# A change to a kernel

A Trainium2 kernel in raw Bass. Each change is traced through the code before it is run; then its result is given, and at the end why.

## The inputs

From the reference program:

~~~python
kernel_name = 'mk_xattn_seq_d4_seqx_r8_5f1086'
~~~

The reference program's inputs, by name, type and shape:

~~~text
x: float32 [32, 64, 256]
ctx_2048: float32 [32, 64, 256]
mask_BxS2_bf1: bool [32, 64]
L0_xattn_ln1_w: float32 [256]
L0_xattn_ln1_b: float32 [256]
L0_xattn_ln2_w: float32 [256]
L0_xattn_ln2_b: float32 [256]
L0_xattn_maa_x: float32 [256]
L0_xattn_maa_w1: float32 [256, 160]
L0_xattn_maa_w2: float32 [5, 32, 256]
L0_xattn_maa_stack: float32 [5, 256]
L0_xattn_time_decay: float32 [256]
L0_xattn_decay_w1: float32 [256, 64]
L0_xattn_decay_w2: float32 [64, 256]
L0_xattn_faaaa: float32 [32, 8]
L0_xattn_Wr: float32 [256, 256]
L0_xattn_Wk: float32 [256, 256]
L0_xattn_Wv: float32 [256, 256]
L0_xattn_Wg: float32 [256, 256]
L0_xattn_Wo: float32 [256, 256]
L0_xattn_gn_w: float32 [256]
L0_xattn_gn_b: float32 [256]
L0_xattn_ffn_maa_k: float32 [256]
L0_xattn_ffn_maa_r: float32 [256]
L0_xattn_ffn_Wk: float32 [256, 256]
L0_xattn_ffn_Wr: float32 [256, 256]
L0_xattn_ffn_Wv: float32 [256, 256]
L1_xattn_Wq: float32 [256, 256]
L1_xattn_Wk: float32 [256, 256]
L1_xattn_Wv: float32 [256, 256]
L1_xattn_Wo: float32 [256, 256]
L1_xattn_ln_gamma: float32 [256]
L1_xattn_ln_beta: float32 [256]
L1_xattn_gate: float32 [1]
L2_xattn_Wn: float32 [64, 64]
L2_xattn_bn: float32 [64]
L2_xattn_Wm: float32 [64, 64]
L2_xattn_bm: float32 [64]
L2_xattn_Wl: float32 [64, 64]
L2_xattn_bl: float32 [64]
L2_xattn_Wo: float32 [64, 64]
L2_xattn_bo: float32 [64]
L3_xattn_ln1_scale: float32 [256]
L3_xattn_ln1_offset: float32 [256]
L3_xattn_wq1: float32 [256, 2048]
L3_xattn_bq1: float32 [2048]
L3_xattn_wk1: float32 [256, 2048]
L3_xattn_bk1: float32 [2048]
L3_xattn_wv1: float32 [256, 2048]
L3_xattn_bv1: float32 [2048]
L3_xattn_wo1: float32 [2048, 256]
L3_xattn_bo1: float32 [256]
L3_xattn_bias_k1: float32 [1, 1, 16, 128]
L3_xattn_bias_v1: float32 [1, 1, 16, 128]
L3_xattn_ln2_scale: float32 [256]
L3_xattn_ln2_offset: float32 [256]
L3_xattn_wq2: float32 [256, 2048]
L3_xattn_bq2: float32 [2048]
L3_xattn_wk2: float32 [256, 2048]
L3_xattn_bk2: float32 [2048]
L3_xattn_wv2: float32 [256, 2048]
L3_xattn_bv2: float32 [2048]
L3_xattn_wo2: float32 [2048, 256]
L3_xattn_bo2: float32 [256]
L3_xattn_bias_k2: float32 [1, 1, 16, 128]
L3_xattn_bias_v2: float32 [1, 1, 16, 128]
L3_xattn_ln_mlp_scale: float32 [256]
L3_xattn_ln_mlp_offset: float32 [256]
L3_xattn_w_fc1: float32 [256, 1024]
L3_xattn_b_fc1: float32 [1024]
L3_xattn_w_fc2: float32 [1024, 256]
L3_xattn_b_fc2: float32 [256]
~~~

## The kernel

This version passes the check below. Parts that the changes do not touch are left out, as marked.

~~~python
from contextlib import ExitStack
import numpy as np
import concourse.bass as bass
from concourse import mybir
F32 = mybir.dt.float32
F32R = mybir.dt.float32r
U8 = mybir.dt.uint8
ACT = mybir.ActivationFunctionType
ALU = mybir.AluOpType
AX = mybir.AxisListType.X
P = 128
B, L, E = 32, 64, 256
C = E // P
NT = B * L // P
GB = 8
GT = GB * L
GJ = GT // P
GROUPS = B // GB
MB = 4
MT = MB * L
MJ = MT // P
TURNS = B // MB
S = 8
# ... lines 24 to 29 left out
K3 = 128
F3 = 1024
FT = F3 // P
WP = 2 * 3 * C * K3 + 2 * E
# ... lines 34 to 58 left out
class Steps:
    def __init__(self, semaphore, names):
        self.sem, self.names, self.next = semaphore, names, 0
    def one(self, name):
        assert self.names[self.next % len(self.names)] == name, (name, self.names[self.next % len(self.names)])
        self.next += 1
        return 1
    def at(self, turn, name):
        return turn * len(self.names) + self.names.index(name) + 1
def program(nc, x, ctx, mask, cols, sq, maa_w1, maa_w2, dec_w1, dec_w2, sel, blocks, w2l, rows3,
# ... lines 69 to 74 left out
    with ExitStack() as whole:
        def alloc(stack):
            return lambda name, shape, dt=F32: stack.enter_context(nc.sbuf_tensor(name, shape, dt))
        def sem(name):
            return whole.enter_context(nc.semaphore(name))
        keep = alloc(whole)
        ps = whole.enter_context(nc.psum_tensor("ps", [P, 8, BANK], F32))
        xres = keep("xres", [P, NT, E])
        ctx_hi = keep("ctx_hi", [P, C, B * L], F32R)
        ctx_lo = keep("ctx_lo", [P, C, B * L], F32R)
        col = keep("col", [P, NCOL])
        eye = keep("eye", [P, P])
        eps = keep("eps", [P, 1])
        brow = keep("brow", [P, 3, E])
        xres_mv = keep("xres_mv", [P, NT, 2])
        wraw = keep("wraw", [P, WP])
# ... lines 91 to 95 left out
def mixers(nc, whole, alloc, sem, ps, k):
    xres, xres_mv, ctx_hi, ctx_lo, col, eye, eps, vec = (
        k[n] for n in ("xres", "xres_mv", "ctx_hi", "ctx_lo", "col", "eye", "eps", "vec"))
    with ExitStack() as stack:
        sb = alloc(stack)
# ... lines 101 to 112 left out
        mv = sb("mv", [P, MJ, 2])
        sd = sb("sd", [P, MJ])
        rs = sb("rs", [P, MJ])
        xn = sb("xn", [P, MJ, E])
# ... lines 117 to 123 left out
        kT = sb("kT", [P, C, MT])
# ... lines 125 to 152 left out
        probs = sb("probs", [P, 4, C * MT])
# ... lines 154 to 161 left out
        ROWS = 4 * C * MB
# ... lines 163 to 207 left out
        def weave(eng, name, part_a, part_b):
            def turn(g, with_a, with_b):
# ... lines 210 to 254 left out
        def _(pe):
# ... lines 256 to 273 left out
            def collect(g, d):
                pe.wait_ge(GA.sem, GA.at(g, f"read {d}"))
                for c in HALVES:
                    last = mm(chan(3)[:, c, :], sel[:, 1, d, :], pr[:, d % 2, c, :], d == 0 and c == 0, d == S - 1,
                              skip_group_check=True)
# ... lines 279 to 287 left out
                pe.wait_ge(VA.sem, VA.at(g, "xn"))
# ... lines 289 to 324 left out
                pe.wait_ge(AA.sem, AA.at(g, "kT"))
# ... lines 326 to 347 left out
                pe.wait_ge(VA.sem, VA.at(g, "att"))
# ... lines 349 to 372 left out
            def part_b(g):
# ... lines 374 to 392 left out
                for i in range(2):
# ... lines 394 to 397 left out
                    for c in HALVES:
                        for b in range(MB):
                            for r in (2 * i, 2 * i + 1):
                                rows, o, at = slice(32 * r, 32 * r + 32), L * (b % 2), (c * MJ + b // 2) * P
# ... lines 402 to 438 left out
                for j in range(MJ):
# ... lines 440 to 442 left out
                    for o in range(2):
                        rows = slice(o * L, (o + 1) * L)
# ... lines 445 to 473 left out
        def _(act):
# ... lines 475 to 481 left out
                act.activation(sd[:], mv[:, :, 1], ACT.Sqrt, bias=eps[:]).then_inc(AA.sem, AA.one("sd"))
# ... lines 483 to 495 left out
                act.copy(kT[:], chan(2)).then_inc(AA.sem, AA.one("kT"))
# ... lines 497 to 530 left out
            def part_b(g):
                yield "in"
                act.wait_ge(VB.sem, VB.at(g, "mv"))
                act.activation(sdb[:, 0, :], mvb[:, 0, :, 1], ACT.Sqrt, bias=eps[:]).then_inc(AB.sem, AB.one("sd"))
# ... lines 535 to 549 left out
                for e in range(2):
                    half = slice(e * L, (e + 1) * L)
# ... lines 552 to 557 left out
                for i in range(2):
                    yield f"scores {i}"
                    act.wait_ge(VB.sem, VB.at(g, f"less {i}"))
                    rows = probs[:, 2 * i:2 * i + 2]
# ... lines 562 to 601 left out
        def _(ve):
# ... lines 603 to 606 left out
            def stats(stat, mean_var, src):
                for j in range(MJ):
                    ve.bn_stats(stat[:, j, :], src[:, j, :])
                ve.drain()
                for j in range(MJ):
                    last = ve.bn_aggr(mean_var[:, j, :], stat[:, j, :])
                return last
            def normalise(dst, src, mean_var, dev, inv):
                ve.reciprocal(inv, dev)
                ve.drain()
                for j in range(MJ):
                    last = ve.tensor_scalar(dst[:, j, :], src[:, j, :], mean_var[:, j, 0:1], inv[:, j:j + 1],
                                            ALU.subtract, ALU.mult)
                return last
# ... lines 621 to 635 left out
                ve.wait_ge(AA.sem, AA.at(g, "sd"))
                normalise(xn, xin, mv, sd[:], rs[:]).then_inc(VA.sem, VA.one("xn"))
# ... lines 638 to 678 left out
                ve.tensor_tensor(th[:], chan(3), sx[:], ALU.add).then_inc(VA.sem, VA.one("att"))
# ... lines 680 to 713 left out
            def part_b(g):
                yield "in"
                ve.wait_ge(cb_in, g * 16 + 16)
                stats(stb, mvb[:, 0], cinb).then_inc(VB.sem, VB.one("mv"))
                ve.wait_ge(AB.sem, AB.at(g, "sd"))
                normalise(cn, cinb, mvb[:, 0], sdb[:, 0, :], rsb[:, 0]).then_inc(VB.sem, VB.one("cn"))
                rows = [slice(i * ROWS // 2, (i + 1) * ROWS // 2) for i in range(2)]
# ... lines 721 to 746 left out
                ve.drain()
                stats(stb, mvb[:, 1], x3).then_inc(VB.sem, VB.one("mv 2"))
                yield "norm2"
                ve.wait_ge(AB.sem, AB.at(g, "sd 2"))
                normalise(xnb, x3, mvb[:, 1], sdb[:, 1, :], rsb[:, 1]).then_inc(VB.sem, VB.one("xn 2"))
                for j in range(MJ):
# ... lines 753 to 756 left out
                    ve.drain()
                    ve.tensor_scalar(red2[:, 0, at], red2[:, 2, at], -1.0, None, ALU.mult).then_inc(VB.sem, VB.one(f"neg2 {j}"))
                for j in range(MJ):
# ... lines 760 to 763 left out
                    ve.drain()
                    rows = p2[:, j, :].rearrange("p (n e) -> p n e", e=E)
# ... lines 766 to 771 left out
                ve.drain()
                for j in range(MJ):
                    ve.bn_stats(stx[:, j, :], xres[:, bass.ds(g * MJ + j, 1), :])
                ve.drain()
                for j in range(MJ):
                    ve.bn_aggr(mvx[:, j, :], stx[:, j, :])
                ve.drain()
# ... lines 779 to 785 left out
            ve.drain()
        @block.gpsimd
        def _(gp):
            def first(g, d):
# ... lines 790 to 792 left out
                gp.tensor_copy(kv[:, d % 2, :, :, 0:1], s0[:, :, bass.ds(g * MB, MB), d:d + 1]).then_inc(GA.sem, GA.one(f"first {d}"))
            def part_a(g):
                yield "lora out"
                for i in range(MIX_G):
                    gp.wait_ge(VA.sem, VA.at(g, f"mixp {i}"))
                    gp.tensor_tensor(seq2(mix[:, i]), seq2(mix[:, i]), xs[:, :, :, 1:], ALU.add).then_inc(GA.sem, GA.one(f"mix {i}"))
                yield "r"
                gp.wait_ge(AA.sem, AA.at(g, "v hi"))
                gp.tensor_tensor(v_lo[:], vT[:].rearrange("p c t -> p (c t)"), v_hi[:].bitcast(F32), ALU.subtract)\
                    .then_inc(GA.sem, GA.one("v lo"))
                for d in D:
# ... lines 804 to 813 left out
                    gp.tensor_tensor(pr[:, d % 2], rT[:], sc[:, d % 2], ALU.mult).then_inc(GA.sem, GA.one(f"read {d}"))
# ... lines 815 to 819 left out
                for hi, lo, source in pieces:
                    last = gp.tensor_copy(hi, source)
                last.then_inc(GA.sem, GA.one("ctx hi"))
                gp.drain()
                for hi, lo, source in pieces:
                    last = gp.tensor_tensor(lo, source, hi.bitcast(F32), ALU.subtract)
                last.then_inc(GA.sem, GA.one("ctx lo"))
            def part_b(g):
# ... lines 828 to 830 left out
                gp.tensor_scalar(mbias[:], masku[:].unsqueeze(2).broadcast_to([P, MJ, 2, L]), 1.0, 3e38, ALU.subtract, ALU.mult)
                gp.drain()
                gp.tensor_scalar(mbias[:], mbias[:], 10.0, None, ALU.mult).then_inc(GB_.sem, GB_.one("mask"))
# ... lines 834 to 837 left out
def attention_mlp(nc, whole, alloc, sem, ps, k):
    xres, ctx_hi, ctx_lo, col, eye, eps, brow, vec, mv, wraw, vrow = (k[n] for n in (
        "xres", "ctx_hi", "ctx_lo", "col", "eye", "eps", "brow", "vec", "xres_mv", "wraw", "vrow"))
    with ExitStack() as stack:
        sb = alloc(stack)
        h_hi = sb("h_hi", [P, C, B * L], F32R)
        h_lo = sb("h_lo", [P, C, B * L], F32R)
        xn = sb("xn3", [P, NT, E])
        v = sb("v3", [P, 2, GJ, 2 * K3])
        st = sb("st3", [P, NT, 6])
        sd = sb("sd3", [P, NT])
        rs = sb("rs3", [P, NT])
        WQ, WK, WV, WO = 0, 2 * C * K3, 4 * C * K3, 6 * C * K3
# ... lines 851 to 864 stand in the diff
        f1_lo = sb("f1_lo", [P, C, F3], F32R)
# ... lines 866 to 905 stand in the diff
            def pair(at):
                sp.wait_ge(s["w_ready"], at)
                sp.dma_start(wraw[:], k["w3"][bass.ds(at, 1)]).then_inc(s["w_loaded"], 16)
# ... lines 909 to 915 stand in the diff
            for g in range(GROUPS):
                sp.wait_ge(s["fc2_added"], g + 1)
                sp.dma_start(k["ot"][:, g * GJ:(g + 1) * GJ, :], xres[:, g * GJ:(g + 1) * GJ, :]).then_inc(s["stored"], 16)
            sp.wait_ge(s["stored"], 16 * GROUPS)
        @block.gpsimd
        def _(gp):
            def pair(par, n, first=False):
                if first and n == 0:
                    gp.wait_ge(s["first_hi_made"], 1)
# ... lines 925 to 931 stand in the diff
                gp.drain()
                gp.tensor_tensor(w_lo[:, par, :], wraw[:], w_hi[:, par, :].bitcast(F32), ALU.subtract)\
                    .then_inc(s["w_ready"], 1)
            pair(0, 0, True)
            pair(1, 1, True)
            with gp.Fori(1, PAIRS) as i:
                for par in range(2):
                    pair(par, i * 2 + par, False)
            gp.wait_ge(s["f_loaded"], 32)
            gp.tensor_copy(f1_hi[:], f1raw[:])
            gp.tensor_copy(f2_hi[:], f2raw[:])
            gp.drain()
            gp.tensor_tensor(f1_lo[:], f1raw[:], f1_hi[:].bitcast(F32), ALU.subtract)
            gp.tensor_tensor(f2_lo[:], f2raw[:], f2_hi[:].bitcast(F32), ALU.subtract).then_inc(s["f_ready"], 1)
        @block.tensor
        def _(pe):
            def products(out, terms, halves):
                every = [(a(c), b(c)) for c in range(halves) for a, b in terms]
# ... lines 950 to 1142 stand in the diff
                for j in range(g * GJ, (g + 1) * GJ):
# ... lines 1144 to 1239 stand in the diff
    return w.reshape(-1, P, w.shape[-1]).transpose(1, 0, 2)
def kernel(**a):
    import concourse.bacc as bacc
    from concourse.bass_utils import run_bass_kernel_spmd
    a = {n: np.asarray(v) for n, v in a.items()}
    l0, l1, l2, l3 = ({n[len(p):]: v for n, v in a.items() if n.startswith(p)}
                      for p in ("L0_xattn_", "L1_xattn_", "L2_xattn_", "L3_xattn_"))
    f32 = np.float32
    vectors = {n: l0[n] for n in ("ln1_w", "ln1_b", "ln2_w", "ln2_b", "maa_x", "time_decay", "gn_w", "gn_b",
# ... lines 1249 to 1254 left out
    for at in ("1", "2"):
        columns += [l3[n + at].reshape(H3, K3).T for n in ("bq", "bk", "bias_k", "bias_v")]
    columns.append(l3["b_fc1"].reshape(FT, P).T)
    columns += [np.tile(l2[n], 2).reshape(P, 1) for n in ("bn", "bm", "bl", "bo")]
    even = (np.arange(P) // D1 % 2 == 0).astype(f32)
    columns += [even.reshape(P, 1), 1 - even.reshape(P, 1), np.broadcast_to(l1["gate"].reshape(1, 1), (P, 1))]
# ... lines 1261 to 1265 left out
    head = n[:, None] // S == n[None, :] // S
    spread = np.stack([head & (n[:, None] % S == d) for d in range(S)], axis=1).astype(f32)
    sel = np.stack([spread, spread.transpose(2, 1, 0)], axis=1)
    blocks = np.stack([head.astype(f32), head.astype(f32) / f32(S)], axis=1)
# ... lines 1270 to 1274 left out
    for at in ("1", "2"):
# ... lines 1276 to 1298 left out
~~~

## The check

Each version is built for the chip and then run in the instruction-level simulator with its race detector on. The run must end, and the outputs must be finite and agree with the reference within bounds. A version can fail by a data race, a semaphore race, a deadlock, NaN or inf, wrong values, a read of memory that it has not written, or a refusal by the build. The simulator fills memory that was never written with NaN and refuses most reads of bytes that still belong to an earlier tile.

## Change 1, to the kernel above

~~~diff
--- before.py
+++ after.py
@@ -851,14 +851,15 @@
         w_hi = sb("w_hi", [P, 2, WP], F32R)
         w_lo = sb("w_lo", [P, 2, WP], F32R)
         vb = sb("vb", [P, 2, 2 * K3])
-        qT = sb("qT", [P, GT])
+        qT = sb("qT", [P, 2, GT])
+        ge = qT
         kT = sb("k3T", [P, 2, GB, L + 1])
-        e = sb("e3", [P, GJ, L + 1])
-        probs = sb("probs3", [P, GJ, L])
-        r3 = sb("r3", [P, 3, GJ])
-        pT = sb("pT", [P, 2, P])
-        c_hi = sb("c_hi", [P, GT], F32R)
-        c_lo = sb("c_lo", [P, GT], F32R)
+        e = sb("e3", [P, 2 * GJ, L + 1])
+        probs = sb("probs3", [P, 2 * GJ, L])
+        r3 = sb("r3", [P, 3, 2 * GJ])
+        pT = sb("pT", [P, 2, 2, P])
+        c_hi = sb("c_hi", [P, 2, GT], F32R)
+        c_lo = sb("c_lo", [P, 2, GT], F32R)
         f1raw = xn[:, 0:NT // 2, :].rearrange("p j e -> p (j e)").rearrange("p (c f) -> p c f", c=C)
         f2raw = xn[:, NT // 2:, :]
         f1_hi = sb("f1_hi", [P, C, F3], F32R)
@@ -866,40 +867,49 @@
         f2_hi = sb("f2_hi", [P, FT, E], F32R)
         f2_lo = sb("f2_lo", [P, FT, E], F32R)
         hb = sb("hb", [P, 2, 4, 2])
-        ge = sb("ge", [P, 2, GT])
         g_hi = ctx_hi[:, 0, 0:2 * GT].rearrange("p (n t) -> p n t", n=2)
         g_lo = ctx_lo[:, 0, 0:2 * GT].rearrange("p (n t) -> p n t", n=2)
         PAIRS = H3 // 2
-        PSLOTS = 2 * GROUPS
         ITER = PAIRS // 2
-        SLOTS = 2 * PSLOTS
-        UNITS = ITER * SLOTS
-        BQ, BK, BV, BS, BC, BO = 0, 1, 2, 3, 4, 6
-        SW = L + 2
+        UNITS = 2 * GROUPS
+        ALL = ITER * UNITS
+        BA, BB, BS, BC, BO = 0, 1, 2, 4, 6
+        SW = 2 * L
         s = {n: sem(n) for n in """stats_made first_hi_made w_loaded w_ready f_loaded f_ready
             q_made q_read k_made k_read v_made v_read scores_made less_made exp_made probs_made
             probs_turned pT_read ctx_made ctx_hi_made ctx_lo_made out_made out_added
+            turned sd_made hT_made xn_made split_made
             fc1_made gelu_made gelu_split fc2_made fc2_added stored""".split()}
-        LP = Steps(sem("norm_tensor_steps"), [f"turned {g}" for g in range(GROUPS)])
-        LA = Steps(sem("norm_scalar_steps"), [f"sd {g}" for g in range(GROUPS)] + [f"hT {g}" for g in range(GROUPS)])
-        LV = Steps(sem("norm_vector_steps"), ["xn 0", "xn 1", "xn 2", "split 0", "xn 3", "split 1", "split 2", "split 3"])
+        HEADS = range(2)
         def tiles(g):
             return slice(g * GJ, (g + 1) * GJ)
         def turned(g):
             return xn[:, tiles(g), :].rearrange("p j e -> p (j e)").rearrange("p (c t) -> p c t", c=C)
         def parts(j):
-            return j % SLOTS // PSLOTS, j % PSLOTS // 2, j % 2
+            return j % UNITS // GROUPS, j % GROUPS
+        def upto(t, g):
+            return t * GROUPS + g + 1
         def unit(att, i, j):
-            return i * SLOTS + (att * UNITS + j + 1)
-        def added(att, i, j):
-            return i * (SLOTS // 2) + (att * (UNITS // 2) + (j + 1) // 2)
-        def turns(eng, slots):
-            slots(0, True, False)
+            return i * UNITS + (att * ALL + j + 1)
+        def head(att, i, j, hd):
+            return i * 2 * UNITS + (att * 2 * ALL + 2 * j + hd + 1)
+        def turns(eng, units):
+            units(0, True, False)
             with eng.Fori(1, ITER - 1) as i:
-                slots(i, False, False)
-            slots(ITER - 1, False, True)
+                units(i, False, False)
+            units(ITER - 1, False, True)
         def passes(a_hi, a_lo, b_hi, b_lo):
             return ((a_hi, b_hi), (a_hi, b_lo), (a_lo, b_hi))
+        def norm_of(att, j, peeled, last):
+            if peeled and j + 1 < GROUPS:
+                return att, j + 1
+            return (att + 1, 0) if last and j == UNITS - 1 else None
+        def stats_of(att, j, peeled, last):
+            if last and j >= UNITS - 2:
+                return att + 1, j - (UNITS - 2)
+            return (att, j + 2) if peeled and att and j < 2 else None
+        LAST = (1, ITER - 1, UNITS - 1)
+        BEFORE = (1, ITER - 1, UNITS - 2)
         block = stack.enter_context(nc.Block())
         @block.sync
         def _(sp):
@@ -909,7 +919,7 @@
                 sp.dma_start(vrow[:], k["vrows"][bass.ds(at, 1)].partition_broadcast(P)).then_inc(s["w_loaded"], 16)
             with sp.Fori(1, 2 * PAIRS - 1) as n:
                 pair(n)
-            sp.wait_ge(LV.sem, LV.at(1, f"split {GROUPS - 1}"))
+            sp.wait_ge(s["split_made"], upto(1, GROUPS - 1))
             sp.dma_start(f1raw, k["fc1"]).then_inc(s["f_loaded"], 16)
             sp.dma_start(f2raw, k["fc2"]).then_inc(s["f_loaded"], 16)
             pair(2 * PAIRS - 1)
@@ -925,7 +935,7 @@
                 else:
                     gp.wait_ge(s["w_loaded"], n * 32)
                     if not first:
-                        gp.wait_ge(s["out_made"], n * PSLOTS - PSLOTS)
+                        gp.wait_ge(s["out_made"], n * GROUPS - GROUPS)
                     gp.nop(nofuse=True)
                     gp.tensor_copy(w_hi[:, par, :], wraw[:])
                 gp.tensor_tensor(vb[:, par, :], vrow[:, 0, :], vrow[:, 1, :], ALU.subtract)
@@ -950,193 +960,245 @@
                 for n, (a, b) in enumerate(every):
                     last = pe.matmul(out, a, b, start=n == 0, stop=n == len(every) - 1)
                 return last
-            def norm(t, g):
-                pe.wait_ge(LV.sem, LV.at(t, f"xn {g}"))
+            def norm(t, g, bank=BS):
+                pe.wait_ge(s["xn_made"], upto(t, g))
                 for c in range(C):
                     for j in range(GJ):
-                        last = pe.transpose(ps[:, 2 * g + c, j * P:(j + 1) * P], xn[:, g * GJ + j, c * P:(c + 1) * P], eye[:])
-                last.then_inc(LP.sem, LP.one(f"turned {g}"))
+                        last = pe.transpose(ps[:, bank + c, j * P:(j + 1) * P], xn[:, g * GJ + j, c * P:(c + 1) * P], eye[:])
+                last.then_inc(s["turned"], 1)
+            def turn_probs(att, i, j, bank):
+                pe.wait_ge(s["probs_made"], unit(att, i, j))
+                for n in range(2 * C):
+                    last = pe.transpose(ps[:, bank, n * P:(n + 1) * P], probs[:, 2 * n:2 * n + 2, :], eye[:])
+                last.then_inc(s["probs_turned"], 1)
+            def heads_out(att, i, j):
+                pp, g = parts(j)
+                for hd in HEADS:
+                    for n in range(GJ):
+                        for half in range(2):
+                            rows = slice(half * L, (half + 1) * L)
+                            for w in range(2):
+                                at = hd * K3 + w * L
+                                last = pe.matmul(ps[w * L:(w + 1) * L, BC + half, (hd * GJ + n) * L:(hd * GJ + n + 1) * L],
+                                                 v[rows, g % 2, n, at:at + L], pT[rows, hd, n // 2, n % 2 * L:(n % 2 + 1) * L],
+                                                 start=True, stop=True)
+                last.then_inc(s["ctx_made"], 1)
+            def project_out(att, i, j, first=False):
+                pp, g = parts(j)
+                pe.wait_ge(s["ctx_lo_made"], unit(att, i, j))
+                if not first:
+                    pe.wait_ge(s["out_added"], unit(att, i, j - 1))
+                for t in range(GJ):
+                    at = (t % 2 * 2 + t // 2) * P
+                    for hd in HEADS:
+                        for n, (a, b) in enumerate(passes(c_hi, c_lo, w_hi, w_lo)):
+                            last = pe.matmul(ps[:, BO + t // 2, (t % 2) * E:(t % 2 + 1) * E], a[:, hd, at:at + P],
+                                             b[:, pp, WO + hd * E:WO + (hd + 1) * E], start=hd == 0 and n == 0 and t % 2 == 0,
+                                             stop=hd == 1 and n == 2, skip_group_check=True)
+                last.then_inc(s["out_made"], 1)
             def attention(att):
                 def acts(part, g, width=GT, at=0):
                     return lambda c: part[:, c, g * GT + at:g * GT + at + width]
-                def turn_probs(i, j):
-                    pe.wait_ge(s["probs_made"], unit(att, i, j))
-                    for p in range(2):
-                        last = pe.transpose(ps[:, BQ, p * P:(p + 1) * P], probs[:, 2 * p:2 * p + 2, :], eye[:])
-                    last.then_inc(s["probs_turned"], 1)
-                def heads_out(i, j):
-                    pp, g, hd = parts(j)
-                    pe.wait_ge(s["pT_read"], unit(att, i, j))
-                    pe.wait_ge(s["v_read"], unit(att, i, j + 1 - hd))
-                    for n in range(GJ):
-                        for half in range(2):
-                            rows = slice(half * L, (half + 1) * L)
-                            last = pe.matmul(ps[:, BC + half, n * L:(n + 1) * L], v[rows, g % 2, n, hd * K3:(hd + 1) * K3],
-                                             pT[rows, n // 2, n % 2 * L:(n % 2 + 1) * L], start=True, stop=True)
-                    last.then_inc(s["ctx_made"], 1)
-                def project_out(i, j, first):
-                    pp, g, hd = parts(j)
-                    pe.wait_ge(s["ctx_lo_made"], unit(att, i, j))
-                    if hd == 0 and not first:
-                        pe.wait_ge(s["out_added"], added(att, i, j - 1))
-                    for t in range(GJ):
-                        at = (t % 2 * 2 + t // 2) * P
-                        for n, (a, b) in enumerate(passes(c_hi, c_lo, w_hi, w_lo)):
-                            last = pe.matmul(ps[:, BO + t // 2, (t % 2) * E:(t % 2 + 1) * E], a[:, at:at + P],
-                                             b[:, pp, WO + hd * E:WO + (hd + 1) * E], start=hd == 0 and n == 0 and t % 2 == 0,
-                                             stop=hd == 1 and n == 2, skip_group_check=True)
-                    last.then_inc(s["out_made"], 1)
-                def slots(i, peeled, last_turn):
-                    for j in range(SLOTS):
-                        pp, g, hd = parts(j)
+                def units(i, peeled, last):
+                    for j in range(UNITS):
+                        pp, g = parts(j)
+                        first = peeled and att == 0 and j == 0
                         def weights(part, at, width=K3):
                             return lambda c: part[:, pp, at + c * width:at + (c + 1) * width]
-                        before = not (peeled and j == 0)
-                        if j % PSLOTS == 0:
+                        def queries(hd):
+                            products(ps[:, BA, :], [(weights(a, WQ + hd * C * K3), acts(b, g))
+                                                    for a, b in passes(w_hi, w_lo, h_hi, h_lo)], C).then_inc(s["q_made"], 1)
+                        def keys(hd):
+                            products(ps[:, BB, :], [(weights(a, WK + hd * C * K3), acts(b, g))
+                                                    for a, b in passes(w_hi, w_lo, ctx_hi, ctx_lo)], C).then_inc(s["k_made"], 1)
+                        def values(half, bank):
+                            for t in range(2):
+                                done = products(ps[:, bank, t * 2 * K3:(t + 1) * 2 * K3],
+                                                [(acts(a, g, P, (2 * half + t) * P), weights(b, WV, 2 * K3))
+                                                 for a, b in passes(ctx_hi, ctx_lo, w_hi, w_lo)], C)
+                            done.then_inc(s["v_made"], 1)
+                        if g == 0:
                             pe.wait_ge(s["w_ready"], i * 2 + (att * PAIRS + pp + 1))
-                        if peeled and pp == 0 and hd == 0:
-                            pe.wait_ge(LV.sem, LV.at(att, f"split {g}"))
-                        if peeled and j == 1:
-                            norm(att, 3)
-                        products(ps[:, BQ, :], [(weights(a, WQ + hd * C * K3), acts(b, g))
-                                                for a, b in passes(w_hi, w_lo, h_hi, h_lo)], C).then_inc(s["q_made"], 1)
-                        if before:
-                            pe.wait_ge(s["k_read"], unit(att, i, j - 1))
-                        products(ps[:, BK, :], [(weights(a, WK + hd * C * K3), acts(b, g))
-                                                for a, b in passes(w_hi, w_lo, ctx_hi, ctx_lo)], C).then_inc(s["k_made"], 1)
-                        if peeled and j == 2:
-                            pe.wait_ge(LA.sem, LA.at(att, "hT 3"))
-                        if not (peeled and j < 2):
-                            project_out(i, j - 2, peeled and j == 2)
-                        pe.wait_ge(s["q_read"], unit(att, i, j))
-                        if before:
-                            turn_probs(i, j - 1)
-                            pe.wait_ge(s["v_read"], unit(att, i, j - 1))
-                        if peeled and j == 0:
-                            pe.wait_ge(LA.sem, LA.at(att, "hT 2"))
-                        for t in range(2):
-                            last = products(ps[:, BV, t * 2 * K3:(t + 1) * 2 * K3],
-                                            [(acts(a, g, P, (2 * hd + t) * P), weights(b, WV, 2 * K3))
-                                             for a, b in passes(ctx_hi, ctx_lo, w_hi, w_lo)], C)
-                        last.then_inc(s["v_made"], 1)
-                        pe.wait_ge(s["k_read"], unit(att, i, j))
-                        if before:
+                        if peeled and pp == 0:
+                            pe.wait_ge(s["split_made"], upto(att, g))
+                        if not first:
+                            pe.wait_ge(s["v_read"], head(att, i, j - 1, 1))
+                        queries(0)
+                        keys(0)
+                        pe.wait_ge(s["q_read"], head(att, i, j, 0))
+                        queries(1)
+                        turn = norm_of(att, j, peeled, last)
+                        if not first and turn:
                             pe.wait_ge(s["less_made"], unit(att, i, j - 1))
-                        for t in range(GJ):
-                            for h in range(2):
-                                place = t // 2 * 4 + t % 2 + 2 * h
-                                last = pe.matmul(ps[h * L:(h + 1) * L, BS, t * SW:t * SW + L + 1],
-                                                 qT[:, (2 * t + h) * L:(2 * t + h + 1) * L], kT[:, hd, place, :],
-                                                 start=True, stop=True)
-                        last.then_inc(s["scores_made"], 1)
-                        if before:
-                            heads_out(i, j - 1)
-                turns(pe, slots)
-                i, j = ITER - 1, SLOTS - 1
-                project_out(i, j - 1, False)
-                turn_probs(i, j)
-                heads_out(i, j)
-                project_out(i, j, False)
+                        if turn:
+                            norm(*turn)
+                        if not (peeled and att == 0 and j < 2):
+                            project_out(att, i, j - 2, peeled and att == 0 and j == 2)
+                        pe.wait_ge(s["k_read"], head(att, i, j, 0))
+                        keys(1)
+                        pe.wait_ge(s["q_read"], head(att, i, j, 1))
+                        if not first:
+                            turn_probs(att, i, j - 1, BA)
+                        pe.wait_ge(s["k_read"], head(att, i, j, 1))
+                        values(0, BB)
+                        if not first:
+                            pe.wait_ge(s["pT_read"], unit(att, i, j - 1))
+                        values(1, BA)
+                        if turn:
+                            pe.wait_ge(s["hT_made"], upto(*turn))
+                        if not first:
+                            pe.wait_ge(s["less_made"], unit(att, i, j - 1))
+                        for hd in HEADS:
+                            for t in range(GJ):
+                                for h in range(2):
+                                    place = t // 2 * 4 + t % 2 + 2 * h
+                                    done = pe.matmul(ps[h * L:(h + 1) * L, BS + hd, t * SW:t * SW + L + 1],
+                                                     qT[:, hd, (2 * t + h) * L:(2 * t + h + 1) * L], kT[:, hd, place, :],
+                                                     start=True, stop=True)
+                        done.then_inc(s["scores_made"], 1)
+                        if not first:
+                            heads_out(att, i, j - 1)
+                turns(pe, units)
+            norm(0, 0)
             for att in range(2):
-                for g in range(GROUPS - 1):
-                    norm(att, g)
                 attention(att)
-            for g in range(GROUPS - 1):
-                norm(2, g)
+            def fc1(m):
+                g, f = m // FT, m % FT
+                if f == 0:
+                    pe.wait_ge(s["split_made"], upto(2, g))
+                if m >= 2:
+                    pe.wait_ge(s["gelu_made"], m - 1)
+                terms = [(lambda c, a=a: a[:, c, f * P:(f + 1) * P], lambda c, b=b: b[:, c, g * GT:(g + 1) * GT])
+                         for a, b in passes(f1_hi, f1_lo, h_hi, h_lo)]
+                products(ps[:, m % 2, :], terms, C).then_inc(s["fc1_made"], 1)
+            def fc2(m):
+                g, f = m // FT, m % FT
+                bank = 2 + g % 2 * 2
+                pe.wait_ge(s["gelu_split"], m + 1)
+                if f == 0 and g >= 2:
+                    pe.wait_ge(s["fc2_added"], g - 1)
+                for t in range(GJ):
+                    three = passes(g_hi, g_lo, f2_hi, f2_lo)
+                    for o, (a, b) in enumerate(three):
+                        last = pe.matmul(ps[:, bank + t // 2, (t % 2) * E:(t % 2 + 1) * E], a[:, m % 2, t * P:(t + 1) * P],
+                                         b[:, f, :], start=f == 0 and o == 0 and t % 2 == 0, stop=f == FT - 1 and o == 2,
+                                         skip_group_check=True)
+                last.then_inc(s["fc2_made"], 1)
+            project_out(*BEFORE)
+            pe.wait_ge(s["v_read"], head(*LAST, 1))
             pe.wait_ge(s["f_ready"], 1)
-            for g in range(GROUPS):
-                pe.wait_ge(LV.sem, LV.at(2, f"split {g}"))
-                for n in range(FT + 1):
-                    m = g * FT + n
-                    if n < FT:
-                        if m >= 2:
-                            pe.wait_ge(s["gelu_made"], m - 1)
-                        terms = [(lambda c, a=a: a[:, c, n * P:(n + 1) * P], lambda c, b=b: b[:, c, g * GT:(g + 1) * GT])
-                                 for a, b in passes(f1_hi, f1_lo, h_hi, h_lo)]
-                        products(ps[:, n % 2, :], terms, C).then_inc(s["fc1_made"], 1)
-                    if g == 0 and n == 1:
-                        norm(2, 3)
-                        pe.wait_ge(LA.sem, LA.at(2, "hT 3"))
-                    if n:
-                        f = n - 1
-                        pe.wait_ge(s["gelu_split"], g * FT + f + 1)
-                        if f == 0 and g:
-                            pe.wait_ge(s["fc2_added"], g)
-                        for t in range(GJ):
-                            three = passes(g_hi, g_lo, f2_hi, f2_lo)
-                            for o, (a, b) in enumerate(three):
-                                last = pe.matmul(ps[:, 4 + t, 0:E], a[:, f % 2, t * P:(t + 1) * P], b[:, f, :],
-                                                 start=f == 0 and o == 0, stop=f == FT - 1 and o == 2)
-                        last.then_inc(s["fc2_made"], 1)
+            fc1(0)
+            turn_probs(*LAST, BB)
+            pe.wait_ge(s["less_made"], unit(*LAST))
+            norm(2, 1)
+            pe.wait_ge(s["pT_read"], unit(*LAST))
+            fc1(1)
+            heads_out(*LAST)
+            pe.wait_ge(s["hT_made"], upto(2, 1))
+            fc2(0)
+            project_out(*LAST)
+            fc1(2)
+            fc2(1)
+            norm(2, 2, BC)
+            fc1(3)
+            fc2(2)
+            fc1(4)
+            pe.wait_ge(s["out_added"], unit(*LAST))
+            norm(2, 3, BO)
+            fc2(3)
+            for m in range(5, GROUPS * FT):
+                fc1(m)
+                if m == FT + 1:
+                    pe.wait_ge(s["hT_made"], upto(2, 2))
+                fc2(m - 1)
+            fc2(GROUPS * FT - 1)
         @block.scalar
         def _(act):
             def deviation(t, g):
                 if t:
-                    act.wait_ge(s["stats_made"], (t - 1) * GROUPS + g + 1)
-                act.activation(sd[:, tiles(g)], mv[:, tiles(g), 1], ACT.Sqrt, bias=eps[:]).then_inc(LA.sem, LA.one(f"sd {g}"))
-            def affine(t, g):
-                act.wait_ge(LP.sem, LP.at(t, f"turned {g}"))
+                    act.wait_ge(s["stats_made"], upto(t - 1, g))
+                act.activation(sd[:, tiles(g)], mv[:, tiles(g), 1], ACT.Sqrt, bias=eps[:]).then_inc(s["sd_made"], 1)
+            def affine(t, g, bank=BS):
+                act.wait_ge(s["turned"], upto(t, g))
                 for c in range(C):
-                    last = act.activation(turned(g)[:, c, :], ps[:, 2 * g + c, :], ACT.Identity,
+                    last = act.activation(turned(g)[:, c, :], ps[:, bank + c, :], ACT.Identity,
                                           bias=vec(f"o{t + 1}", c), scale=vec(f"s{t + 1}", c))
-                last.then_inc(LA.sem, LA.one(f"hT {g}"))
+                last.then_inc(s["hT_made"], 1)
+            def probs_out(att, i, j, bank=BA):
+                act.wait_ge(s["probs_turned"], unit(att, i, j))
+                act.copy(pT[:].rearrange("p h n q -> p (h n q)"), ps[:, bank, :]).then_inc(s["pT_read"], 1)
+            def ctx_out(att, i, j):
+                pp, g = parts(j)
+                act.wait_ge(s["ctx_made"], unit(att, i, j))
+                for hd in HEADS:
+                    act.activation(c_hi[:, hd].rearrange("p (a x) -> p a x", a=2), ps[:, BC:BC + 2, hd * GT // 2:(hd + 1) * GT // 2],
+                                   ACT.Identity, bias=hb[:, pp, 3, hd:hd + 1]).then_inc(s["ctx_hi_made"], 1)
             def attention(att):
-                def probs_out(i, j):
-                    act.wait_ge(s["probs_turned"], unit(att, i, j))
-                    act.copy(pT[:], ps[:, BQ, 0:2 * P].rearrange("p (n q) -> p n q", n=2)).then_inc(s["pT_read"], 1)
-                def ctx_out(i, j):
-                    pp, g, hd = parts(j)
-                    act.wait_ge(s["ctx_made"], unit(att, i, j))
-                    act.activation(c_hi[:].rearrange("p (a x) -> p a x", a=2), ps[:, BC:BC + 2, 0:GT // 2], ACT.Identity,
-                                   bias=hb[:, pp, 3, hd:hd + 1]).then_inc(s["ctx_hi_made"], 1)
-                def slots(i, peeled, last_turn):
-                    for j in range(SLOTS):
-                        pp, g, hd = parts(j)
-                        if j % PSLOTS == 0:
+                def units(i, peeled, last):
+                    for j in range(UNITS):
+                        pp, g = parts(j)
+                        first = peeled and att == 0 and j == 0
+                        def queries(hd):
+                            act.wait_ge(s["q_made"], head(att, i, j, hd))
+                            act.activation(qT[:, hd], ps[:, BA, :], ACT.Identity, bias=hb[:, pp, 0, hd:hd + 1])\
+                                .then_inc(s["q_read"], 1)
+                        def keys(hd):
+                            act.wait_ge(s["k_made"], head(att, i, j, hd))
+                            if g == 0:
+                                act.copy(kT[:, hd, :, L:L + 1], hb[:, pp, 2, hd:hd + 1].unsqueeze(1).broadcast_to([P, GB, 1]))
+                            act.activation(kT[:, hd, :, 0:L], ps[:, BB, :].rearrange("p (b l) -> p b l", b=GB), ACT.Identity,
+                                           bias=hb[:, pp, 1, hd:hd + 1]).then_inc(s["k_read"], 1)
+                        if g == 0:
                             for m, name in enumerate(("bq", "bk", "bias_k", "bias_v")):
                                 act.copy(hb[:, pp, m, :], col[:, bass.ds(i * 4 + (H0[name, att] + 2 * pp), 2)])
                             act.drain()
-                        act.wait_ge(s["q_made"], unit(att, i, j))
-                        act.activation(qT[:], ps[:, BQ, :], ACT.Identity, bias=hb[:, pp, 0, hd:hd + 1]).then_inc(s["q_read"], 1)
-                        act.wait_ge(s["k_made"], unit(att, i, j))
-                        if g == 0:
-                            act.copy(kT[:, hd, :, L:L + 1], hb[:, pp, 2, hd:hd + 1].unsqueeze(1).broadcast_to([P, GB, 1]))
-                        act.activation(kT[:, hd, :, 0:L], ps[:, BK, :].rearrange("p (b l) -> p b l", b=GB), ACT.Identity,
-                                       bias=hb[:, pp, 1, hd:hd + 1]).then_inc(s["k_read"], 1)
-                        if peeled and j == 1:
-                            affine(att, 3)
-                        if not (peeled and j == 0):
-                            probs_out(i, j - 1)
-                            if last_turn and pp and j % 2 == 0 and g >= 2:
-                                deviation(att + 1, g - 2)
-                            ctx_out(i, j - 1)
+                        queries(0)
+                        keys(0)
+                        queries(1)
+                        turn = norm_of(att, j, peeled, last)
+                        if turn:
+                            affine(*turn)
+                        keys(1)
+                        if not first:
+                            probs_out(att, i, j - 1)
+                        due = stats_of(att, j, peeled, last)
+                        if due:
+                            deviation(*due)
+                        if not first:
+                            ctx_out(att, i, j - 1)
                         act.wait_ge(s["less_made"], unit(att, i, j))
                         act.activation(e[:], e[:], ACT.Exp, scale=float(K3) ** -0.5).then_inc(s["exp_made"], 1)
-                turns(act, slots)
-                probs_out(ITER - 1, SLOTS - 1)
-                ctx_out(ITER - 1, SLOTS - 1)
-                deviation(att + 1, 2)
-                deviation(att + 1, 3)
-                for g in range(GROUPS - 1):
-                    affine(att + 1, g)
-            for g in range(GROUPS):
-                deviation(0, g)
-            act.copy(w_hi[:, 0, :], wraw[:]).then_inc(s["first_hi_made"], 1)
-            for g in range(GROUPS - 1):
-                affine(0, g)
-            for att in range(2):
-                attention(att)
-            for m in range(GROUPS * FT):
+                turns(act, units)
+            def gelu(m):
                 act.wait_ge(s["fc1_made"], m + 1)
                 if m >= 2:
                     act.wait_ge(s["gelu_split"], m - 1)
                 act.activation(ge[:, m % 2, :], ps[:, m % 2, :], ACT.Gelu, bias=col[:, FC0 + m % FT:FC0 + m % FT + 1])\
                     .then_inc(s["gelu_made"], 1)
-                if m == 1:
-                    affine(2, 3)
+            for g in range(GROUPS):
+                deviation(0, g)
+            act.copy(w_hi[:, 0, :], wraw[:]).then_inc(s["first_hi_made"], 1)
+            affine(0, 0)
+            for att in range(2):
+                attention(att)
+            gelu(0)
+            probs_out(*LAST, BB)
+            affine(2, 1)
+            ctx_out(*LAST)
+            deviation(2, 2)
+            gelu(1)
+            gelu(2)
+            affine(2, 2, BC)
+            deviation(2, 3)
+            gelu(3)
+            gelu(4)
+            affine(2, 3, BO)
+            for m in range(5, GROUPS * FT):
+                gelu(m)
         @block.vector
         def _(ve):
             def stats(t, g):
+                ve.drain()
                 for j in range(g * GJ, (g + 1) * GJ):
                     ve.bn_stats(st[:, j, :], xres[:, j, :])
                 ve.drain()
@@ -1144,96 +1206,118 @@
                     last = ve.bn_aggr(mv[:, j, :], st[:, j, :])
                 last.then_inc(s["stats_made"], 1)
             def normalise(t, g):
-                ve.wait_ge(LA.sem, LA.at(t, f"sd {g}"))
+                ve.wait_ge(s["sd_made"], upto(t, g))
                 ve.reciprocal(rs[:, tiles(g)], sd[:, tiles(g)])
                 ve.drain()
                 if t == 2 and g == 0:
                     ve.wait_ge(s["f_ready"], 1)
                 for j in range(g * GJ, (g + 1) * GJ):
                     last = ve.tensor_scalar(xn[:, j, :], xres[:, j, :], mv[:, j, 0:1], rs[:, j:j + 1], ALU.subtract, ALU.mult)
-                last.then_inc(LV.sem, LV.one(f"xn {g}"))
+                last.then_inc(s["xn_made"], 1)
             def split(t, g):
-                ve.wait_ge(LA.sem, LA.at(t, f"hT {g}"))
+                ve.wait_ge(s["hT_made"], upto(t, g))
                 hi, lo = h_hi[:, :, g * GT:(g + 1) * GT], h_lo[:, :, g * GT:(g + 1) * GT]
                 ve.tensor_copy(hi, turned(g))
                 ve.drain()
-                ve.tensor_tensor(lo, turned(g), hi.bitcast(F32), ALU.subtract).then_inc(LV.sem, LV.one(f"split {g}"))
-            def after(t, n):
-                ve.tensor_tensor(xres[:, tiles(n), :], xres[:, tiles(n), :], brow[:, t:t + 1, :].broadcast_to([P, GJ, E]), ALU.add)
-                if n + 1 < GROUPS:
-                    split(t, n + 1)
+                ve.tensor_tensor(lo, turned(g), hi.bitcast(F32), ALU.subtract).then_inc(s["split_made"], 1)
+            def add_bias(t, g):
+                ve.tensor_tensor(xres[:, tiles(g), :], xres[:, tiles(g), :], brow[:, t:t + 1, :].broadcast_to([P, GJ, E]), ALU.add)
+            def ctx_lo_part(att, i, j):
+                pp, g = parts(j)
+                ve.wait_ge(s["ctx_hi_made"], head(att, i, j, 1))
+                for hd in HEADS:
+                    last = ve.scalar_tensor_tensor(c_lo[:, hd].rearrange("p (a x) -> p a x", a=2),
+                                                   ps[:, BC:BC + 2, hd * GT // 2:(hd + 1) * GT // 2], hb[:, pp, 3, hd:hd + 1],
+                                                   c_hi[:, hd].bitcast(F32).rearrange("p (a x) -> p a x", a=2),
+                                                   ALU.add, ALU.subtract)
+                last.then_inc(s["ctx_lo_made"], 1)
+            def add_out(att, i, j):
+                pp, g = parts(j)
+                ve.wait_ge(s["out_made"], unit(att, i, j))
+                ve.tensor_tensor(xres[:, tiles(g), :], ps[:, BO:BO + 2, :].rearrange("p a (b x) -> p (a b) x", x=E),
+                                 xres[:, tiles(g), :], ALU.add).then_inc(s["out_added"], 1)
             def attention(att):
-                def ctx_lo_part(i, j):
-                    pp, g, hd = parts(j)
-                    ve.wait_ge(s["ctx_hi_made"], unit(att, i, j))
-                    ve.scalar_tensor_tensor(c_lo[:].rearrange("p (a x) -> p a x", a=2), ps[:, BC:BC + 2, 0:GT // 2],
-                                            hb[:, pp, 3, hd:hd + 1], c_hi[:].bitcast(F32).rearrange("p (a x) -> p a x", a=2),
-                                            ALU.add, ALU.subtract).then_inc(s["ctx_lo_made"], 1)
-                def add_out(i, j):
-                    pp, g, hd = parts(j)
-                    ve.wait_ge(s["out_made"], unit(att, i, j))
-                    ve.tensor_tensor(xres[:, tiles(g), :], ps[:, BO:BO + 2, :].rearrange("p a (b x) -> p (a b) x", x=E),
-                                     xres[:, tiles(g), :], ALU.add).then_inc(s["out_added"], 1)
-                def slots(i, peeled, last_turn):
-                    for j in range(SLOTS):
-                        pp, g, hd = parts(j)
-                        if hd and not (peeled and j < 3):
-                            add_out(i, j - 2)
-                        ve.wait_ge(s["v_made"], unit(att, i, j))
-                        if j % PSLOTS == 0:
+                def units(i, peeled, last):
+                    for j in range(UNITS):
+                        pp, g = parts(j)
+                        first = peeled and att == 0 and j == 0
+                        if not (peeled and att == 0 and j < 2):
+                            add_out(att, i, j - 2)
+                        due = stats_of(att, j, peeled, last)
+                        if due:
+                            stats(*due)
+                        if g == 0:
                             ve.wait_ge(s["w_ready"], i * 2 + (att * PAIRS + pp + 1))
-                        ve.tensor_tensor(v[:, g % 2, 2 * hd:2 * hd + 2], ps[:, BV, :].rearrange("p (t x) -> p t x", t=2),
-                                         vb[:, pp:pp + 1, :].broadcast_to([P, 2, 2 * K3]), ALU.add).then_inc(s["v_read"], 1)
+                        for half in range(2):
+                            ve.wait_ge(s["v_made"], head(att, i, j, half))
+                            ve.tensor_tensor(v[:, g % 2, 2 * half:2 * half + 2],
+                                             ps[:, (BB, BA)[half], :].rearrange("p (t x) -> p t x", t=2),
+                                             vb[:, pp:pp + 1, :].broadcast_to([P, 2, 2 * K3]), ALU.add).then_inc(s["v_read"], 1)
+                        turn = norm_of(att, j, peeled, last)
+                        if turn:
+                            split(*turn)
+                        if due:
+                            normalise(*due)
+                        elif peeled and att == 0 and j < 2:
+                            normalise(0, j + 2)
                         ve.wait_ge(s["scores_made"], unit(att, i, j))
-                        sc3 = ps[:, BS, 0:GJ * SW].rearrange("p (b x) -> p b x", x=SW)[:, :, 0:L + 1]
-                        ve.tensor_reduce(r3[:, 0, :], sc3, AX, ALU.max)
+                        scores = ps[:, BS:BS + 2, :].rearrange("p a (b x) -> p (a b) x", x=SW)[:, :, 0:L + 1]
+                        ve.tensor_reduce(r3[:, 0, :], scores, AX, ALU.max)
                         ve.drain()
-                        ve.tensor_tensor(e[:], sc3, r3[:, 0, :].unsqueeze(2).broadcast_to([P, GJ, L + 1]), ALU.subtract)\
+                        ve.tensor_tensor(e[:], scores, r3[:, 0, :].unsqueeze(2).broadcast_to([P, 2 * GJ, L + 1]), ALU.subtract)\
                             .then_inc(s["less_made"], 1)
-                        if not (peeled and j == 0):
-                            ctx_lo_part(i, j - 1)
+                        if not first:
+                            ctx_lo_part(att, i, j - 1)
                         ve.wait_ge(s["exp_made"], unit(att, i, j))
                         ve.tensor_reduce(r3[:, 1, :], e[:], AX, ALU.add)
                         ve.drain()
                         ve.reciprocal(r3[:, 2, :], r3[:, 1, :])
                         ve.drain()
-                        ve.tensor_tensor(probs[:], e[:, :, 0:L], r3[:, 2, :].unsqueeze(2).broadcast_to([P, GJ, L]), ALU.mult)\
+                        ve.tensor_tensor(probs[:], e[:, :, 0:L], r3[:, 2, :].unsqueeze(2).broadcast_to([P, 2 * GJ, L]), ALU.mult)\
                             .then_inc(s["probs_made"], 1)
-                        if peeled and j < GROUPS:
-                            after(att, j)
-                        if last_turn and pp and g:
-                            if hd:
-                                stats(att + 1, g - 1)
-                            elif g >= 2:
-                                normalise(att + 1, g - 2)
-                turns(ve, slots)
-                ctx_lo_part(ITER - 1, SLOTS - 1)
-                normalise(att + 1, 2)
-                add_out(ITER - 1, SLOTS - 1)
-                ve.drain()
-                stats(att + 1, 3)
-                split(att + 1, 0)
-                normalise(att + 1, 3)
-            for g in range(GROUPS - 1):
-                normalise(0, g)
+                        if peeled and pp:
+                            add_bias(att, g)
+                turns(ve, units)
+            def split_gelu(m):
+                ve.wait_ge(s["gelu_made"], m + 1)
+                if m >= 2:
+                    ve.wait_ge(s["fc2_made"], m - 1)
+                ve.tensor_copy(g_hi[:, m % 2, :], ge[:, m % 2, :])
+                ve.drain()
+                ve.tensor_tensor(g_lo[:, m % 2, :], ge[:, m % 2, :], g_hi[:, m % 2, :].bitcast(F32), ALU.subtract)\
+                    .then_inc(s["gelu_split"], 1)
+            def add_mlp(g):
+                bank = 2 + g % 2 * 2
+                ve.wait_ge(s["fc2_made"], (g + 1) * FT)
+                ve.tensor_tensor(xres[:, tiles(g), :], ps[:, bank:bank + 2, :].rearrange("p a (b x) -> p (a b) x", x=E),
+                                 xres[:, tiles(g), :], ALU.add).then_inc(s["fc2_added"], 1)
+            normalise(0, 0)
+            normalise(0, 1)
             split(0, 0)
-            normalise(0, 3)
             for att in range(2):
                 attention(att)
-            for g in range(GROUPS):
-                for f in range(FT):
-                    m = g * FT + f
-                    ve.wait_ge(s["gelu_made"], m + 1)
-                    if m >= 2:
-                        ve.wait_ge(s["fc2_made"], m - 1)
-                    ve.tensor_copy(g_hi[:, m % 2, :], ge[:, m % 2, :])
-                    ve.drain()
-                    ve.tensor_tensor(g_lo[:, m % 2, :], ge[:, m % 2, :], g_hi[:, m % 2, :].bitcast(F32), ALU.subtract)\
-                        .then_inc(s["gelu_split"], 1)
-                    if m < GROUPS:
-                        after(2, m)
-                ve.wait_ge(s["fc2_made"], (g + 1) * FT)
-                ve.tensor_tensor(xres[:, tiles(g), :], ps[:, 4:8, 0:E], xres[:, tiles(g), :], ALU.add).then_inc(s["fc2_added"], 1)
+            add_out(*BEFORE)
+            stats(2, 2)
+            split_gelu(0)
+            ctx_lo_part(*LAST)
+            split(2, 1)
+            normalise(2, 2)
+            split_gelu(1)
+            add_out(*LAST)
+            stats(2, 3)
+            split_gelu(2)
+            split(2, 2)
+            normalise(2, 3)
+            split_gelu(3)
+            split_gelu(4)
+            split(2, 3)
+            for m in range(5, GROUPS * FT):
+                split_gelu(m)
+                if m - 5 < GROUPS:
+                    add_bias(2, m - 5)
+                if m % FT == 0:
+                    add_mlp(m // FT - 1)
+            add_mlp(GROUPS - 1)
 def _halves(v):
     return v.reshape(C, P).T
 def _kxm(w):
~~~

### Trace

1. Hunks in order.
   - Tiles: `qT`, `pT`, `c_hi` and `c_lo` gain a head axis. `e`, `probs` and `r3` go from 4 to 8 blocks. `ge` becomes an alias of `qT`.
   - Names: `UNITS` = 8, banks BA=0, BB=1, BS=2-3, BC=4-5, BO=6-7, `SW` = 128. The Steps `LP`, `LA`, `LV` become `turned`, `sd_made`, `hT_made`, `xn_made`, `split_made`.
   - Sync and gpsimd: the wait for the MLP weight load, and `n * GROUPS - GROUPS` for weight slots.
   - Tensor: one unit does both heads; norms move into BS; new MLP tail.
   - Scalar and vector: matching units, stats, splits and tail.

2. Space. Growth is qT +2048, ge −4096, e +1040, probs +1024, r3 +48, pT +1024, c_hi and c_lo +4096, so +5184 bytes. Printed attention tiles: 32768+16384+8192+512+32768+2048+4096+4160+2080+2048+96+2048+8192+32768+64 = 148224. Kept: 16384+32768+512+4+3072+128+8192 = 61060. With `vrow` at two rows of 256 floats (2048, inferred from its use) the sum is 211332. The Trainium skill's SBUF page leaves about 208 KiB, about 212,800 bytes. `col` has about 1,500 bytes, or about 370 columns; its printed parts look far smaller. `NCOL` is left out, so a small risk stays.

3. Do BA and BB get overwritten before being read? Unit j starts with `v_read >= head(j-1,1)`, so both value halves have left BB and BA. `queries(1)` follows `q_read(j,0)`, and `keys(1)` follows `k_read(j,0)`. `turn_probs` into BA follows `q_read(j,1)`; `values(0, BB)` follows `k_read(j,1)`; `values(1, BA)` follows `pT_read(j-1)`. Unit 0 of attention 0 has no predecessor. At attention 1, unit 0, `head(1,0,-1,1)` = 2*ALL, every earlier value read. Closed.

4. BS holds norms and scores. `norm(*turn)` and the scores wait `less_made(j-1)`; the scores also wait `hT_made` for the turn. `norm(0,0)` is drained before unit 0's scores, since `split_made >= 1` needs hT. Score columns are t*128..t*128+64, and the reader takes exactly 65 of each 128, so no unwritten word is read. The `(a b)` index is hd*4+t, matching `e` and `probs`.

5. Does the split head output collide? `heads_out` writes partitions w*64.. in bank BC+half from rows half*64... Row tile 0 always uses bank 4 and row tile 64 bank 5. The PSUM page objects only to different row tiles in one bank; column tiles take disjoint partitions. Columns (hd*4+n)*64 match `hd*GT//2`. Bank reuse waits `ctx_lo_made(j-2)` inside `project_out(j-2)`, earlier in unit j. At j=1 of attention 0 nothing was written before. The order of `c_hi` columns and `at` is half*256 + (n//2)*128, equal to `(t%2*2+t//2)*P`.

6. SBUF reuse. qT and kT for j are written after q_made and k_made, behind scores j-1 on the tensor queue, whose matmuls complete in order. pT for j-1 is written after `probs_turned`, behind `heads_out(j-2)`. v parity g%2 is refilled after `v_made(j)`, behind `heads_out(j-2)`. probs j is written after scores_made(j), behind the transposes of j-1. c_hi is rewritten after ctx_made(j-1), behind `project_out(j-2)`; c_lo follows ctx_hi_made.

7. Weight slots. Pair n reuses the slot of n-2 and waits `out_made >= 4n-4`, exactly all units through pair n-2. At unit 4n the tensor queue has issued 4n-2 outputs, so no cycle. A middle trip adds 8 to unit counts and 16 to head counts per i.

8. Norm schedule. Attention 0: xn 0 and 1 come before the loop, xn 2 and 3 in units 0 and 1, norms 1,2,3 in units 0,1,2. In the last turn, units 6 and 7 do `add_out` of units 4 and 5 and stats of groups 0 and 1. Attention 1's units 0 and 1 do `add_out(-2)`, `(-1)`, groups 2 and 3 by modulo, then stats 2 and 3. Counts run in order: `stats_made` for (2,0) is 5, `xn_made` is 9. The leading `ve.drain()` in `stats` covers the read after `add_out`. `add_bias` runs at peeled units 4-7, after every normalise and before the next stats.

9. xn is aliased by f1raw and f2raw. The DMA waits split_made 8, the last read of attention 1's turned data. `normalise(2,0)` in unit 6 waits `f_ready`; gpsimd's last pair needs out_made for all but the last eight units, reached by unit 1 of the last turn. No deadlock.

10. Tail. `fc1(0)` uses bank 0 after the last v_read; its fc1_made follows scores LAST, so `gelu(0)` may overwrite qT. turn_probs uses BB, and `fc1(1)` waits pT_read. g_hi over ctx_hi is written after fc1_made, behind every ctx read. `fc2(0)` in banks 2-3 waits hT (2,1). `norm(2,2,BC)` follows ctx_lo_made LAST; `norm(2,3,BO)` waits out_added LAST.

11. Could the tail lock? Scalar: gelu 0, probs, affine 1, ctx, deviation 2, gelu 1, gelu 2 (needs split 1), affine 2. Vector: add BEFORE, stats 2, split 0, ctx_lo, split group 1, normalise 2, split 1, add LAST, stats 3, split 2 (needs fc2_made 1). Tensor: fc2(1) needs split 2 counted, which needs only gelu 1 and deviation 2. Then fc1(3), fc2(2), fc1(4), norm 3 each find their counts. At m=9, `hT_made` 11 frees banks 4-5; m=17 needs fc2_added 1, made by `add_mlp(0)` at m=8; m=25 needs 2, made at m=16.

12. fc2 shares a bank between two column groups. Only t even with f=0, o=0 starts, so t odd overwrites on clear bits, then both accumulate. This is the skill's first idiom, closed.

13. No fault is found. The riskiest new access is gelu's write into `ge = qT`, closed by `act.wait_ge(s["fc1_made"], m + 1)` behind the last scores. The remaining doubt is the unprinted width of `col` and the tight space. Forecast: a pass.

Verdict before the run: it passes the check (chance of passing: 85 in 100).

### Result

The version passed the check. It also gave the right result on a Trainium2 chip.

## Why change 1 passed

A near version failed with a data race:

~~~text
PsumBankConflict: PSUM bank conflict (core 0): DVE READ(ps) and the earlier Activation READ(ps) both use PSUM bank 4, partitions 0-31, and nothing orders them: the earlier instruction is Activation instruction #446 and engine DVE is only synchronized with Activation instructions through #445.
Prior Instruction I-9580 : ACT Activation out=[dt.float32r@c_hi_set+512:[[1024, 128], [1, 512]]] in=[dt.float32@ps_set+2304:[[4096, 128], [512, 2], [1, 256]], dt.float32@hb_set+7:[[16, 128], [1, 1]], 1, 0] func=ActivationFunctionType.Identity  update:S[ctx_hi_made]++1
[cut]
~~~

From that version to this one:

~~~diff
--- before.py
+++ after.py
@@ -974,5 +974,4 @@
             def heads_out(att, i, j):
                 pp, g = parts(j)
-                pe.wait_ge(s["pT_read"], unit(att, i, j))
                 for hd in HEADS:
                     for n in range(GJ):
@@ -1093,7 +1092,7 @@
             pe.wait_ge(s["less_made"], unit(*LAST))
             norm(2, 1)
-            heads_out(*LAST)
             pe.wait_ge(s["pT_read"], unit(*LAST))
             fc1(1)
+            heads_out(*LAST)
             pe.wait_ge(s["hT_made"], upto(2, 1))
             fc2(0)
@@ -1226,6 +1225,6 @@
             def ctx_lo_part(att, i, j):
                 pp, g = parts(j)
+                ve.wait_ge(s["ctx_hi_made"], head(att, i, j, 1))
                 for hd in HEADS:
-                    ve.wait_ge(s["ctx_hi_made"], head(att, i, j, hd))
                     last = ve.scalar_tensor_tensor(c_lo[:, hd].rearrange("p (a x) -> p a x", a=2),
                                                    ps[:, BC:BC + 2, hd * GT // 2:(hd + 1) * GT // 2], hb[:, pp, 3, hd:hd + 1],
~~~

The easiest place to break is bank 4-5 (`BC`), where both heads' contexts now lie side by side: head 0 in columns 0-255 and head 1 in 256-511 of each bank. ScalarE reads it in two activations, each incrementing `ctx_hi_made`; VectorE then reads the same banks in two `scalar_tensor_tensor` instructions.

`ve.wait_ge(s["ctx_hi_made"], head(att, i, j, 1))` stands before the loop, so both ScalarE reads have finished before VectorE's first.

The near version waited per head inside the loop. VectorE's head 0 read then needed only the first increment, while the head 1 activation could still be reading. The message shows this: `ps_set+2304` is 4*512+256, `c_hi_set+512` and `hb_set+7` are head 1, it is Activation #446, and VectorE was synchronized only through #445. The VectorE instruction is not named; it is likely the head 0 read.

The columns differ, yet the rule is by bank and quadrant. It comes from the message and from the Trainium skill's PSUM page, which measured ScalarE read against VectorE read on disjoint columns as a collision with wrong data.

Reuse of the banks is held too: `project_out` waits for `ctx_lo_made` before the tensor queue reaches the next `heads_out`.

The trace in hindsight. The forecast was right. Steps 3 to 6 and 10 settled most bank and buffer reuse, but the risk the near version shows was not argued. Step 6 says only "c_lo follows ctx_hi_made"; it never asks which count, nor whether ScalarE and VectorE meet in bank 4 or 5. Step 13 named `ge = qT` as riskiest instead.

Step 11 is false in "needs only gelu 1 and deviation 2": before `split_gelu(1)` the vector queue also waits for `out_made` of `BEFORE`, `ctx_hi_made` of `LAST` head 1, and `hT_made` 10. All are supplied, so no deadlock follows.

Step 2 left `col` and `vrow` to unprinted lines; its printed sum of 211332 recounts, and the build's acceptance settles the space doubt.

To carry over. When one PSUM bank comes to hold two heads' results read by ScalarE and then VectorE, check that the reader's wait covers the other engine's last access to that bank, not merely the access to the same columns.
